# A change to a kernel

A Trainium2 kernel in Tile. Each change is traced through the code before it is run; then its result is given, and at the end why.

## The inputs

From the reference program:

~~~python
kernel_name = 'mk_adj_resnorm_d2_adj_512_ad221b'
def setup_inputs(seed: int = 0):
    np.random.seed(seed)
    _w = jnp.asarray
    def _rec_inputs():
        import jax
        import jax.numpy as jnp
        _gk = jax.random.key(seed)
        x = -0.0003929 + 0.9999 * jax.random.normal(jax.random.fold_in(_gk, 1), (64, 256, 512), jnp.float32)
        _w = (1.0 + jnp.arange(256, dtype=jnp.float32)) ** -0.5
        _w = _w / _w.mean()
        _pij = jnp.clip(0.125 * _w[:, None] * _w[None, :], 0.0, 1.0)
        _a = jax.random.uniform(jax.random.fold_in(_gk, 2), (64, 256, 256)) < _pij
        _a = jnp.logical_or(_a, jnp.swapaxes(_a, -1, -2))
        _a = jnp.logical_or(_a, jnp.eye(256, dtype=bool))
        _af = _a.astype(jnp.float32)
        _af = _af * jax.random.uniform(jax.random.fold_in(_gk, 3), (64, 256, 256), jnp.float32, 0.05, 1)
        adj = _af
        _nm = jnp.ones((64, 256), dtype=bool)
        nodemask = jnp.where(_nm, 1.0, 0.0).astype(jnp.float32)
        return x, adj, nodemask
    x, adj, nodemask = _rec_inputs()
    def _L0_gnn_setup():
        import jax, jax.numpy as jnp
        import numpy as np
        B, N, F_IN, F_HID, F_OUT = (32, 1024, 512, 512, 512)
        def _gcn_layer(x, adj, W, b):
            support = jnp.einsum('bnf,fh->bnh', x, W)
            return jnp.einsum('bnm,bmh->bnh', adj, support) + b
        key = jax.random.key(seed)
        ks = jax.random.split(key, 8)
        def xavier(k, fan_in, fan_out):
            bound = float(np.sqrt(6.0 / (fan_in + fan_out)))
            return jax.random.uniform(k, (fan_in, fan_out), jnp.float32, -bound, bound)
        return {'batch_graph': jax.random.normal(ks[0], (B, N, F_IN), jnp.float32), 'adj': jax.random.uniform(ks[1], (B, N, N), jnp.float32), 'W1': xavier(ks[2], F_IN, F_HID), 'b1': jnp.zeros((F_HID,), jnp.float32), 'W2': xavier(ks[3], F_HID, F_HID), 'b2': jnp.zeros((F_HID,), jnp.float32), 'W3': xavier(ks[4], F_HID, F_OUT), 'b3': jnp.zeros((F_OUT,), jnp.float32)}
    _L0_gnn_all = _L0_gnn_setup()
    _L0_gnn_in = {k: v for k, v in _L0_gnn_all.items() if k in ('W1', 'b1', 'W2', 'b2', 'W3', 'b3', )}
    del _L0_gnn_all
    def _L1_gnn_setup():
        import jax, jax.numpy as jnp
        import numpy as np
        B, N, IN_DIM, ATT_DIM = (2, 8192, 512, 512)
        key = jax.random.key(seed)
        k1, k2, k3, k4 = jax.random.split(key, 4)
        X = jax.random.normal(k1, (B, N, IN_DIM), dtype=jnp.float32)
        adj = jax.random.uniform(k2, (B, N, N), dtype=jnp.float32)
        mask = jnp.ones((B, N), dtype=jnp.float32)
        Wqk = jax.random.normal(k3, (IN_DIM, 2 * ATT_DIM), dtype=jnp.float32) / np.sqrt(IN_DIM)
        Wv = jax.random.normal(k4, (IN_DIM, IN_DIM), dtype=jnp.float32) / np.sqrt(IN_DIM)
        return {'X': X, 'adj': adj, 'mask': mask, 'Wqk': Wqk, 'Wv': Wv}
    _L1_gnn_all = _L1_gnn_setup()
    _L1_gnn_in = {k: v for k, v in _L1_gnn_all.items() if k in ('Wqk', 'Wv', )}
    del _L1_gnn_all
    return {
        "x": x,
        "adj": adj,
        "nodemask": nodemask,
        "L0_gnn_W1": _L0_gnn_in["W1"],
        "L0_gnn_b1": _L0_gnn_in["b1"],
        "L0_gnn_W2": _L0_gnn_in["W2"],
        "L0_gnn_b2": _L0_gnn_in["b2"],
        "L0_gnn_W3": _L0_gnn_in["W3"],
        "L0_gnn_b3": _L0_gnn_in["b3"],
        "L1_gnn_Wqk": _L1_gnn_in["Wqk"],
        "L1_gnn_Wv": _L1_gnn_in["Wv"],
    }
~~~

## The kernel

This version passes the check below.

~~~python
import math
from contextlib import ExitStack
import concourse.bass as bass
import concourse.tile as tile
from concourse import mybir
from concourse.masks import make_identity
from concourse._compat import with_exitstack
FP = mybir.dt.float32
AF = mybir.ActivationFunctionType
OP = mybir.AluOpType
AX = mybir.AxisListType
P = 128
PAIR = 2
G = PAIR
@with_exitstack
def gcn_then_graph_attention(ctx: ExitStack, tc: tile.TileContext, xT, xN, adjT, mask, W1, b1, W2, b2, W3, b3,
                             WqT, WkT, Wv, out):
    nc = tc.nc
    NPAIR = xT.shape[0]
    N, D = 256, 512
    NH, DC = N // P, D // P
    HD = D // 2
    EPS = 1e-5
    ISCALE = 1.0 / math.sqrt(D)
    KEYS = ("T1", "T2", "T3", "T4")
    const = ctx.enter_context(tc.tile_pool(name="const", bufs=1))
    pool = ctx.enter_context(tc.tile_pool(name="work", bufs=1))
    small = ctx.enter_context(tc.tile_pool(name="small", bufs=4))
    psum = ctx.enter_context(tc.tile_pool(name="psum", bufs=8, space=bass.MemoryType.PSUM))
    def bank(shape=(P, G, N)):
        return psum.tile(list(shape), FP, name="ps", tag="ps")
    def tmp():
        return pool.tile([P, D], FP, name="tmp", bufs=6)
    def add(o, a, b):
        nc.vector.tensor_tensor(o, a, b, op=OP.add)
    def padd(o, a, b, op=OP.add):
        nc.gpsimd.tensor_tensor(o, a, b, op=op)
    def load_xT(i):
        t = pool.tile([P, DC, G, N], FP, name="xT", bufs=1)
        nc.sync.dma_start(t, xT[i].rearrange("p (c g n) -> p c g n", c=DC, g=G))
        return [t[:, :2], t[:, 2:]]
    def load_adj(i):
        t = pool.tile([P, NH, G, N], FP, name="aT", bufs=2)
        nc.sync.dma_start(t, adjT[i].rearrange("p (k g n) -> p k g n", k=NH, g=G))
        return t
    def load_x(i):
        t = pool.tile([P, G, NH, D], FP, name="x", tag="x", bufs=1)
        nc.sync.dma_start(t, xN[i].rearrange("p (g h f) -> p g h f", g=G, h=NH))
        return t
    def b_sums(B, Ts, eng):
        sub = OP.subtract
        eng.tensor_tensor(Ts[0], B[1], B[0], op=sub)
        eng.tensor_tensor(Ts[1], B[3], Ts[0], op=sub)
        eng.tensor_tensor(Ts[2], B[3], B[1], op=sub)
        eng.tensor_tensor(Ts[3], B[2], Ts[1], op=sub)
    def halves(t, w):
        return t[:, :w], t[:, w:]
    def shaped(shape):
        t = tmp()
        return t.rearrange("p (a b) -> p a b", a=shape[1]) if len(shape) == 3 else t
    def seven(mm, shape, c11, c12, c21, c22, plus=None):
        x = bank(shape)
        mm(1, x, True)
        t1 = shaped(shape)
        nc.scalar.copy(t1, x)
        if plus is not None:
            padd(t1, t1, plus[0])
        yield
        v = bank(shape)
        mm(7, v, True)
        yield
        mm(6, x, False)
        u = shaped(shape)
        nc.scalar.copy(u, x)
        yield
        y = bank(shape)
        mm(2, y, True)
        c11(y, t1)
        yield
        mm(5, x, False)
        q = shaped(shape)
        nc.scalar.copy(q, x)
        if plus is not None:
            padd(q, q, plus[2])
            padd(u, u, plus[1])
        c22(v, q)
        yield
        mm(3, x, False)
        c12(x)
        yield
        mm(4, v, False)
        c21(v, u)
        yield
    def load_w(w, n):
        q = []
        for k in range(2):
            for j in range(2):
                if (k, j) == (0, 1):
                    t = tmp().rearrange("p (c f) -> p c f", c=2)
                else:
                    t = const.tile([P, 2, HD], FP, name=f"w{n}_{k}{j}")
                q.append(t)
                nc.sync.dma_start(t, w[k * HD:(k + 1) * HD, j * HD:(j + 1) * HD].rearrange("(c p) f -> p c f", p=P))
        ts = [const.tile([P, 2, HD], FP, name=f"w{n}_{s}") for s in KEYS]
        b_sums(q, ts, nc.vector)
        return {1: q[0], 2: q[2], 3: q[3], 4: ts[3], 5: ts[0], 6: ts[1], 7: ts[2]}
    xTs = load_xT(0)
    wl = [load_w(W1, 1)]
    aT0 = load_adj(0)
    bcol = []
    for n, b in ((1, b1), (2, b2)):
        t = const.tile([P, DC], FP, name=f"b{n}")
        nc.sync.dma_start(t, b)
        bcol.append(t)
    wl.append(load_w(W2, 2))
    wl.append(load_w(W3, 3))
    b3b = const.tile([P, D], FP, name="b3b")
    nc.sync.dma_start(b3b, b3.partition_broadcast(P))
    mask_t = const.tile([P, NH, NPAIR * G], FP, name="mask_t")
    nc.sync.dma_start(mask_t, mask.rearrange("p (h b) -> p h b", h=NH))
    mask_s = const.tile([P, NH, NPAIR * G], FP, name="mask_s")
    nc.vector.tensor_scalar(mask_s, mask_t, ISCALE, None, op0=OP.mult)
    ident = const.tile([P, P], FP, name="ident")
    make_identity(nc, ident)
    eps = const.tile([P, 1], FP, name="eps")
    nc.vector.memset(eps, EPS)
    mv = {}
    def make_m():
        qk = []
        for name, w in (("q", WqT), ("k", WkT)):
            qk.append([])
            for d in range(DC):
                if name == "k":
                    t = pool.tile([P, D], FP, name="wkT", tag="sup", bufs=7)
                elif d % 2 == 0:
                    two = pool.tile([P, 2, D], FP, name="wqT", tag="act", bufs=4)
                    t = two[:, 0]
                else:
                    t = two[:, 1]
                nc.sync.dma_start(t, w[d * P:(d + 1) * P, :])
                qk[-1].append(t)
        m = [pool.tile([P, 2, D], FP, name="m0", tag="v", bufs=2), const.tile([P, 2, D], FP, name="m1")]
        v0 = const.tile([P, 2, D], FP, name="v0")
        nc.sync.dma_start(v0, Wv[:HD].rearrange("(c p) f -> p c f", p=P))
        v1 = const.tile([P, 2, D], FP, name="v1")
        nc.sync.dma_start(v1, Wv[HD:].rearrange("(c p) f -> p c f", p=P))
        yield
        for f in range(DC):
            pt = bank((P, D))
            for d in range(DC):
                for j in range(DC):
                    nc.tensor.matmul(pt[:, j * P:(j + 1) * P], lhsT=qk[0][d][:, f * P:(f + 1) * P],
                                     rhs=qk[1][d][:, j * P:(j + 1) * P], start=(d == 0 and j == 0),
                                     stop=(d == DC - 1), skip_group_check=True)
            nc.scalar.copy(m[f // 2][:, f % 2, :], pt)
            yield
        ts = [const.tile([P, 2, D], FP, name=f"mv_{s}") for s in KEYS]
        b_sums((v0, m[0], v1, m[1]), ts, nc.gpsimd)
        mv.update({1: v0, 2: v1, 3: m[1], 4: ts[3], 5: ts[0], 6: ts[1], 7: ts[2]})
        yield
    def a_sums(blk, shape):
        S = [pool.tile(list(shape), FP, name="S", tag="S", bufs=6) for _ in range(4)]
        sub = OP.subtract
        padd(S[2], blk(0, 0), blk(1, 0), sub)
        padd(S[0], blk(1, 0), blk(1, 1))
        padd(S[1], S[0], blk(0, 0), sub)
        padd(S[3], blk(0, 1), S[1], sub)
        return {1: blk(0, 0), 2: blk(0, 1), 4: blk(1, 1), 5: S[0], 6: S[1], 7: S[2], 3: S[3]}
    def support(hT, w):
        src = a_sums(lambda h, k: hT[k][:, :, :, h * P:(h + 1) * P], (P, 2, G, P))
        C = [[pool.tile([P, G, HD], FP, name="sup", tag="sup", bufs=7) for _ in range(2)] for _ in range(2)]
        def mm(n, ps, first):
            for g in range(G):
                for c in range(2):
                    nc.tensor.matmul(ps[:, g], lhsT=src[n][:, c, g], rhs=w[n][:, c], start=(first and g == 0 and c == 0),
                                     stop=(g == G - 1 and c == 1), skip_group_check=True)
        yield from seven(mm, (P, G, HD), lambda y, t: add(C[0][0], y, t), lambda x: nc.scalar.copy(C[0][1], x),
                         lambda v, t: add(C[1][0], v, t), lambda v, t: add(C[1][1], v, t))
        return C
    def aggregate(C, aT, b):
        hT = [pool.tile([P, 2, G, N], FP, name="hT", tag="act", bufs=4) for _ in range(2)]
        for c in range(DC):
            ps = bank()
            for g in range(G):
                for k in range(NH):
                    nc.tensor.matmul(ps[:, g], lhsT=C[k][c // 2][:, g, (c % 2) * P:(c % 2 + 1) * P],
                                     rhs=aT[:, k, g], start=(g == 0 and k == 0), stop=(g == G - 1 and k == NH - 1),
                                     skip_group_check=True)
            nc.scalar.activation(hT[c // 2][:, c % 2], ps, AF.Relu, bias=b[:, c:c + 1])
            yield
        return hT
    def adj_sums(aT):
        S = pool.tile([P, 4, G, P], FP, name="aS", bufs=1)
        blk = lambda i, k: aT[:, k, :, i * P:(i + 1) * P]
        sub = OP.subtract
        padd(S[:, 0], blk(1, 0), blk(1, 1))
        padd(S[:, 1], S[:, 0], blk(0, 0), sub)
        padd(S[:, 2], blk(0, 0), blk(1, 0), sub)
        padd(S[:, 3], blk(0, 1), S[:, 1], sub)
        return {1: blk(0, 0), 2: blk(0, 1), 4: blk(1, 1), 5: S[:, 0], 6: S[:, 1], 7: S[:, 2], 3: S[:, 3]}
    def adj_times(aS, B, c11, c12, c21, c22, plus=None):
        Ts = [pool.tile([P, G, HD], FP, name="T", tag="T", bufs=4) for _ in range(4)]
        b_sums((B[0][0], B[0][1], B[1][0], B[1][1]), Ts, nc.gpsimd)
        mov = {1: B[0][0], 2: B[1][0], 3: B[1][1], 4: Ts[3], 5: Ts[0], 6: Ts[1], 7: Ts[2]}
        def mm(n, ps, first):
            for g in range(G):
                nc.tensor.matmul(ps[:, g], lhsT=aS[n][:, g], rhs=mov[n][:, g], start=(first and g == 0),
                                 stop=(g == G - 1), skip_group_check=True)
        yield from seven(mm, (P, G, HD), c11, c12, c21, c22, plus=plus)
    def stats(src):
        st = small.tile([P, NH, 6], FP, name="st")
        mvt = small.tile([P, NH, 2], FP, name="mv")
        for h in range(NH):
            nc.vector.bn_stats(st[:, h, :], src[:, h, :])
            nc.vector.bn_aggr(mvt[:, h, :], st[:, h, :])
        sd = small.tile([P, NH], FP, name="sd")
        nc.scalar.activation(sd, mvt[:, :, 1], AF.Sqrt, bias=eps)
        rs = small.tile([P, NH], FP, name="rs")
        nc.vector.reciprocal(rs, sd)
        return mvt, rs
    def layernorm(t):
        mvt, rs = stats(t)
        for h in range(NH):
            nc.vector.tensor_scalar(t[:, h, :], t[:, h, :], mvt[:, h, 0:1], rs[:, h:h + 1],
                                    op0=OP.subtract, op1=OP.mult)
    def softmax_rows(w):
        pw = bank((G, N))
        for h in range(NH):
            nc.tensor.transpose(pw[:, h * P:(h + 1) * P], w[:, h, :], ident)
        nmax = small.tile([G, 1], FP, name="nmax")
        nc.vector.tensor_reduce(nmax, pw, AX.X, OP.max, negate=True)
        e = small.tile([G, N], FP, name="e", bufs=1)
        tot = small.tile([G, 1], FP, name="tot")
        nc.scalar.activation(e, pw, AF.Exp, bias=nmax, accum_out=tot)
        rtot = small.tile([G, 1], FP, name="rtot")
        nc.vector.reciprocal(rtot, tot)
        sm = small.tile([G, N], FP, name="smx", bufs=1)
        nc.vector.tensor_scalar(sm, e, rtot, None, op0=OP.mult)
        return sm
    def softmax_cols(sm):
        ps = bank((P, NH, G))
        for h in range(NH):
            nc.tensor.transpose(ps[:, h, :], sm[:, h * P:(h + 1) * P], ident[:G, :G])
        s = small.tile([P, NH, G], FP, name="s", bufs=2)
        nc.vector.tensor_copy(s, ps)
        return s
    def front(i, hT, aT):
        C = yield from support(hT, wl[0])
        nxt = load_xT(i + 1) if i + 1 < NPAIR else None
        hT = yield from aggregate(C, aT, bcol[0])
        C = yield from support(hT, wl[1])
        hT = yield from aggregate(C, aT, bcol[1])
        return hT, nxt
    def back(i, hT, aT, prev):
        x = load_x(i)
        if prev is not None:
            sm = softmax_rows(prev[2])
        src = support(hT, wl[2])
        for _ in range(3):
            next(src)
            yield
        for g in range(G):
            for h in range(NH):
                padd(x[:, g, h, :], x[:, g, h, :], b3b)
        if prev is not None:
            s = softmax_cols(sm)
            for g in range(G):
                finish(i - 1, g, prev, s)
        C = yield from src
        aS = adj_sums(aT)
        r = pool.tile([P, G, NH, D], FP, name="r", bufs=1)
        xb = lambda h, j: x[:, :, h, j * HD:(j + 1) * HD]
        rb = lambda h, j: r[:, :, h, j * HD:(j + 1) * HD]
        yield from adj_times(aS, C, lambda y, t: add(rb(0, 0), y, t), lambda x: add(rb(0, 1), x, xb(0, 1)),
                             lambda v, t: add(rb(1, 0), v, t), lambda v, t: add(rb(1, 1), v, t),
                             plus=(xb(0, 0), xb(1, 0), xb(1, 1)))
        tr = pool.tile([P, 4, NH, 2, 32, 2, G], FP, name="tr", bufs=1)
        x1T = pool.tile([P, NH, 2, P, 2, G], FP, name="x1T", bufs=1)
        for g in range(G):
            layernorm(r[:, g])
            for h in range(NH):
                for k in range(2):
                    nc.vector.transpose(tr[:, :, h, k, :, :, g].rearrange("p q j c -> p c q j"),
                                        r[:, g, h, k * HD:(k + 1) * HD].rearrange("p (c q j) -> p c q j", c=2, q=4))
        for q in range(4):
            for a in range(4):
                nc.sync.dma_start(x1T[q * 32:(q + 1) * 32, :, :, a * 32:(a + 1) * 32].rearrange("p h k j c g -> p (h k) (j c g)"),
                                  tr[a * 32:(a + 1) * 32, q].rearrange("p h k j c g -> p (h k) (j c g)"))
        yield 8
        xm = pool.tile([P, G, NH, D], FP, name="xm", tag="x", bufs=1)
        for h in range(NH):
            for g in range(G):
                b = i * G + g
                nc.scalar.activation(xm[:, g, h, :], r[:, g, h, :], AF.Copy, scale=mask_t[:, h, b:b + 1])
        xmb = [[xm[:, :, h, j * HD:(j + 1) * HD] for j in range(2)] for h in range(2)]
        src = a_sums(lambda h, k: x1T[:, h, k], (P, P, 2, G))
        gt = pool.tile([P, NH, G, D], FP, name="gt", bufs=1)
        gb = lambda h, j: gt[:, h, :, j * HD:(j + 1) * HD]
        w = small.tile([P, NH, G], FP, name="w", bufs=2)
        vs = [None] * G
        def attention(g):
            b = i * G + g
            v = pool.tile([P, NH, D], FP, name="v", tag="v", bufs=2)
            def mm(n, ps, first):
                for c in range(2):
                    nc.tensor.matmul(ps, lhsT=src[n][:, :, c, g], rhs=mv[n][:, c], start=(first and c == 0),
                                     stop=(c == 1), skip_group_check=True)
            def score(y, h):
                prod = tmp()
                nc.vector.scalar_tensor_tensor(prod, y, mask_s[:, h, b:b + 1], gt[:, h, g, :], op0=OP.mult,
                                               op1=OP.mult, accum_out=w[:, h, g:g + 1])
            def c22(ps, t):
                y = tmp()
                add(y, ps, t)
                score(y, 1)
            vs[g] = v
            yield from seven(mm, (P, D), lambda y, t: add(v[:, 0, :], y, t), lambda x: score(x, 0),
                             lambda ps, t: add(v[:, 1, :], ps, t), c22)
        yield from adj_times(aS, xmb, lambda y, t: add(gb(0, 0), y, t), lambda x: nc.scalar.copy(gb(0, 1), x),
                             lambda v, t: add(gb(1, 0), v, t), lambda v, t: add(gb(1, 1), v, t))
        for g in range(G):
            yield from attention(g)
        return r, vs, w
    def finish(i, g, prev, s):
        r, vs, _ = prev
        for h in range(NH):
            nc.vector.scalar_tensor_tensor(vs[g][:, h, :], vs[g][:, h, :], s[:, h, g:g + 1], r[:, g, h, :],
                                           op0=OP.mult, op1=OP.add)
        layernorm(vs[g])
        nc.sync.dma_start(out[i, :, g * NH * D:(g + 1) * NH * D].rearrange("p (h f) -> p h f", h=NH), vs[g])
    def run(*gens):
        res = [None] * len(gens)
        live = {k: 0 for k in range(len(gens))}
        while live:
            k = min(live, key=live.get)
            try:
                hold = next(gens[k])
                live[k] += 1 + (hold or 0)
            except StopIteration as e:
                res[k] = e.value
                del live[k]
        return res
    aTs = aT0
    state = prev = None
    for i in range(NPAIR + 1):
        gens = []
        if i < NPAIR:
            aT = aT0 if i == 0 else load_adj(i)
            gens.append(front(i, xTs, aT))
        if i == 0:
            gens.append(make_m())
        else:
            gens.append(back(i - 1, state[0], state[1], prev))
        res = run(*gens)
        if i > 0:
            prev = res[-1]
        if i < NPAIR:
            hT, xTs = res[0]
            state = (hT, aT)
    sm = softmax_rows(prev[2])
    s = softmax_cols(sm)
    for g in range(G):
        finish(NPAIR - 1, g, prev, s)
def kernel(**inputs):
    import numpy as np
    import concourse.bacc as bacc
    from concourse.bass_utils import run_bass_kernel_spmd
    a = {k: np.asarray(v) for k, v in inputs.items()}
    B, N, D = a["x"].shape
    NP = B // PAIR
    x6 = a["x"].reshape(NP, PAIR, 2, P, D)
    aj = a["adj"].reshape(NP, PAIR, N, 2, P)
    D2 = a["L1_gnn_Wqk"].shape[1] // 2
    col = lambda b: b.reshape(D // P, P).T
    feeds = {
        "xT": a["x"].reshape(NP, PAIR, N, D // P, P).transpose(0, 4, 3, 1, 2).reshape(NP, P, -1),
        "xN": x6.transpose(0, 3, 1, 2, 4).reshape(NP, P, -1),
        "adjT": aj.transpose(0, 4, 3, 1, 2).reshape(NP, P, -1),
        "mask": a["nodemask"].reshape(B, 2, P).transpose(2, 1, 0).reshape(P, -1),
        "W1": a["L0_gnn_W1"], "b1": col(a["L0_gnn_b1"]), "W2": a["L0_gnn_W2"], "b2": col(a["L0_gnn_b2"]),
        "W3": a["L0_gnn_W3"], "b3": a["L0_gnn_b3"],
        "WqT": a["L1_gnn_Wqk"][:, :D2].T, "WkT": a["L1_gnn_Wqk"][:, D2:].T, "Wv": a["L1_gnn_Wv"],
    }
    nc = bacc.Bacc("TRN2", target_bir_lowering=False, num_devices=1)
    arrays, args = {}, []
    for name, v in feeds.items():
        v = np.ascontiguousarray(v)
        arrays[f"in_{name}"] = v
        args.append(nc.dram_tensor(f"in_{name}", v.shape, mybir.dt.from_np(v.dtype), kind="ExternalInput").ap())
    args.append(nc.dram_tensor("out_0", (NP, P, PAIR * 2 * D), FP, kind="ExternalOutput").ap())
    with tile.TileContext(nc) as tc:
        gcn_then_graph_attention(tc, *args)
    r = run_bass_kernel_spmd(nc, [arrays], core_ids=[0])
    o = r.results[0]["out_0"].reshape(NP, P, PAIR, 2, D)
    return np.ascontiguousarray(o.transpose(0, 2, 3, 1, 4).reshape(B, N, D))
~~~

## The check

Each version is built for the chip and then run in the instruction-level simulator with its race detector on. The run must end, and the outputs must be finite and agree with the reference within bounds. A version can fail by a data race, a semaphore race, a deadlock, NaN or inf, wrong values, a read of memory that it has not written, or a refusal by the build. The simulator fills memory that was never written with NaN and refuses most reads of bytes that still belong to an earlier tile. Tile gives a tile its slot at its first write; tiles of one tag take their slots in the order in which the code first writes them, while other ready work may be reordered; a deadlock over slots is found when the kernel is built.

## Change 1, to the kernel above

~~~diff
--- before.py
+++ after.py
@@ -25,8 +25,11 @@
     KEYS = ("T1", "T2", "T3", "T4")
     const = ctx.enter_context(tc.tile_pool(name="const", bufs=1))
     pool = ctx.enter_context(tc.tile_pool(name="work", bufs=1))
-    small = ctx.enter_context(tc.tile_pool(name="small", bufs=4))
+    small = ctx.enter_context(tc.tile_pool(name="small", bufs=2))
+    dram = ctx.enter_context(tc.tile_pool(name="dram", bufs=2, space=bass.MemoryType.DRAM))
     psum = ctx.enter_context(tc.tile_pool(name="psum", bufs=8, space=bass.MemoryType.PSUM))
+    E = mybir.EngineType
+    ctx.enter_context(tc.manual_schedule(engines={E.PE, E.DVE, E.Activation, E.Pool, E.SP}))
     def bank(shape=(P, G, N)):
         return psum.tile(list(shape), FP, name="ps", tag="ps")
     def tmp():
@@ -49,12 +52,10 @@
         return t
     def b_sums(B, Ts, eng):
         sub = OP.subtract
+        eng.tensor_tensor(Ts[2], B[3], B[1], op=sub)
         eng.tensor_tensor(Ts[0], B[1], B[0], op=sub)
         eng.tensor_tensor(Ts[1], B[3], Ts[0], op=sub)
-        eng.tensor_tensor(Ts[2], B[3], B[1], op=sub)
         eng.tensor_tensor(Ts[3], B[2], Ts[1], op=sub)
-    def halves(t, w):
-        return t[:, :w], t[:, w:]
     def shaped(shape):
         t = tmp()
         return t.rearrange("p (a b) -> p a b", a=shape[1]) if len(shape) == 3 else t
@@ -93,9 +94,9 @@
         yield
     def load_w(w, n):
         q = []
-        for k in range(2):
+        for k in (1, 0):
             for j in range(2):
-                if (k, j) == (0, 1):
+                if (k, j) == (1, 1):
                     t = tmp().rearrange("p (c f) -> p c f", c=2)
                 else:
                     t = const.tile([P, 2, HD], FP, name=f"w{n}_{k}{j}")
@@ -106,7 +107,7 @@
         return {1: q[0], 2: q[2], 3: q[3], 4: ts[3], 5: ts[0], 6: ts[1], 7: ts[2]}
     xTs = load_xT(0)
     wl = [load_w(W1, 1)]
-    aT0 = load_adj(0)
+    aTs = {0: load_adj(0)}
     bcol = []
     for n, b in ((1, b1), (2, b2)):
         t = const.tile([P, DC], FP, name=f"b{n}")
@@ -114,6 +115,7 @@
         bcol.append(t)
     wl.append(load_w(W2, 2))
     wl.append(load_w(W3, 3))
+    aTs[1] = load_adj(1)
     b3b = const.tile([P, D], FP, name="b3b")
     nc.sync.dma_start(b3b, b3.partition_broadcast(P))
     mask_t = const.tile([P, NH, NPAIR * G], FP, name="mask_t")
@@ -126,19 +128,12 @@
     nc.vector.memset(eps, EPS)
     mv = {}
     def make_m():
-        qk = []
-        for name, w in (("q", WqT), ("k", WkT)):
-            qk.append([])
-            for d in range(DC):
-                if name == "k":
-                    t = pool.tile([P, D], FP, name="wkT", tag="sup", bufs=7)
-                elif d % 2 == 0:
-                    two = pool.tile([P, 2, D], FP, name="wqT", tag="act", bufs=4)
-                    t = two[:, 0]
-                else:
-                    t = two[:, 1]
+        wq = pool.tile([P, DC, D], FP, name="wqT", tag="r", bufs=1)
+        qk = [[wq[:, d] for d in range(DC)],
+              [pool.tile([P, D], FP, name="wkT", tag="T", bufs=4) for _ in range(DC)]]
+        for d in range(DC):
+            for t, w in ((qk[0][d], WqT), (qk[1][d], WkT)):
                 nc.sync.dma_start(t, w[d * P:(d + 1) * P, :])
-                qk[-1].append(t)
         m = [pool.tile([P, 2, D], FP, name="m0", tag="v", bufs=2), const.tile([P, 2, D], FP, name="m1")]
         v0 = const.tile([P, 2, D], FP, name="v0")
         nc.sync.dma_start(v0, Wv[:HD].rearrange("(c p) f -> p c f", p=P))
@@ -158,16 +153,19 @@
         b_sums((v0, m[0], v1, m[1]), ts, nc.gpsimd)
         mv.update({1: v0, 2: v1, 3: m[1], 4: ts[3], 5: ts[0], 6: ts[1], 7: ts[2]})
         yield
-    def a_sums(blk, shape):
-        S = [pool.tile(list(shape), FP, name="S", tag="S", bufs=6) for _ in range(4)]
+    def a_sums(blk, part=None):
+        S = [pool.tile([P, 2, G, P], FP, name="S", tag="S", bufs=11) for _ in range(4)]
         sub = OP.subtract
-        padd(S[2], blk(0, 0), blk(1, 0), sub)
-        padd(S[0], blk(1, 0), blk(1, 1))
-        padd(S[1], S[0], blk(0, 0), sub)
-        padd(S[3], blk(0, 1), S[1], sub)
-        return {1: blk(0, 0), 2: blk(0, 1), 4: blk(1, 1), 5: S[0], 6: S[1], 7: S[2], 3: S[3]}
-    def support(hT, w):
-        src = a_sums(lambda h, k: hT[k][:, :, :, h * P:(h + 1) * P], (P, 2, G, P))
+        def first():
+            padd(S[2], blk(0, 0), blk(1, 0), sub)
+        def rest(n=3):
+            padd(S[0], blk(1, 0), blk(1, 1))
+            padd(S[1], S[0], blk(0, 0), sub)
+            padd(S[3], blk(0, 1), S[1], sub)
+        return {1: blk(0, 0), 2: blk(0, 1), 4: blk(1, 1), 5: S[0], 6: S[1], 7: S[2], 3: S[3]}, first, rest
+    def lower_first(hT):
+        return lambda h, k: hT[1 - k][:, :, :, h * P:(h + 1) * P]
+    def support(src, w):
         C = [[pool.tile([P, G, HD], FP, name="sup", tag="sup", bufs=7) for _ in range(2)] for _ in range(2)]
         def mm(n, ps, first):
             for g in range(G):
@@ -179,7 +177,8 @@
         return C
     def aggregate(C, aT, b):
         hT = [pool.tile([P, 2, G, N], FP, name="hT", tag="act", bufs=4) for _ in range(2)]
-        for c in range(DC):
+        src, first, rest = a_sums(lower_first(hT))
+        for c in (2, 3, 0, 1):
             ps = bank()
             for g in range(G):
                 for k in range(NH):
@@ -187,8 +186,12 @@
                                      rhs=aT[:, k, g], start=(g == 0 and k == 0), stop=(g == G - 1 and k == NH - 1),
                                      skip_group_check=True)
             nc.scalar.activation(hT[c // 2][:, c % 2], ps, AF.Relu, bias=b[:, c:c + 1])
+            if c == 3:
+                first()
+            if c == 1:
+                rest()
             yield
-        return hT
+        return src
     def adj_sums(aT):
         S = pool.tile([P, 4, G, P], FP, name="aS", bufs=1)
         blk = lambda i, k: aT[:, k, :, i * P:(i + 1) * P]
@@ -198,31 +201,27 @@
         padd(S[:, 2], blk(0, 0), blk(1, 0), sub)
         padd(S[:, 3], blk(0, 1), S[:, 1], sub)
         return {1: blk(0, 0), 2: blk(0, 1), 4: blk(1, 1), 5: S[:, 0], 6: S[:, 1], 7: S[:, 2], 3: S[:, 3]}
-    def adj_times(aS, B, c11, c12, c21, c22, plus=None):
+    def t_sums(B):
         Ts = [pool.tile([P, G, HD], FP, name="T", tag="T", bufs=4) for _ in range(4)]
         b_sums((B[0][0], B[0][1], B[1][0], B[1][1]), Ts, nc.gpsimd)
+        return Ts
+    def adj_times(aS, B, Ts, c11, c12, c21, c22, plus=None):
         mov = {1: B[0][0], 2: B[1][0], 3: B[1][1], 4: Ts[3], 5: Ts[0], 6: Ts[1], 7: Ts[2]}
         def mm(n, ps, first):
             for g in range(G):
                 nc.tensor.matmul(ps[:, g], lhsT=aS[n][:, g], rhs=mov[n][:, g], start=(first and g == 0),
                                  stop=(g == G - 1), skip_group_check=True)
         yield from seven(mm, (P, G, HD), c11, c12, c21, c22, plus=plus)
-    def stats(src):
-        st = small.tile([P, NH, 6], FP, name="st")
-        mvt = small.tile([P, NH, 2], FP, name="mv")
-        for h in range(NH):
-            nc.vector.bn_stats(st[:, h, :], src[:, h, :])
-            nc.vector.bn_aggr(mvt[:, h, :], st[:, h, :])
-        sd = small.tile([P, NH], FP, name="sd")
-        nc.scalar.activation(sd, mvt[:, :, 1], AF.Sqrt, bias=eps)
-        rs = small.tile([P, NH], FP, name="rs")
+    def row_stats(st, src):
+        nc.vector.bn_stats(st, src)
+    def inv_std(mvt):
+        sd = small.tile([P, NH, G], FP, name="sd")
+        nc.scalar.activation(sd, mvt[:, :, :, 1], AF.Sqrt, bias=eps)
+        rs = small.tile([P, NH, G], FP, name="rs")
         nc.vector.reciprocal(rs, sd)
-        return mvt, rs
-    def layernorm(t):
-        mvt, rs = stats(t)
-        for h in range(NH):
-            nc.vector.tensor_scalar(t[:, h, :], t[:, h, :], mvt[:, h, 0:1], rs[:, h:h + 1],
-                                    op0=OP.subtract, op1=OP.mult)
+        nb = small.tile([P, NH, G], FP, name="nb")
+        nc.vector.scalar_tensor_tensor(nb, mvt[:, :, :, 0], -1.0, rs, op0=OP.mult, op1=OP.mult)
+        return rs, nb
     def softmax_rows(w):
         pw = bank((G, N))
         for h in range(NH):
@@ -234,9 +233,8 @@
         nc.scalar.activation(e, pw, AF.Exp, bias=nmax, accum_out=tot)
         rtot = small.tile([G, 1], FP, name="rtot")
         nc.vector.reciprocal(rtot, tot)
-        sm = small.tile([G, N], FP, name="smx", bufs=1)
-        nc.vector.tensor_scalar(sm, e, rtot, None, op0=OP.mult)
-        return sm
+        nc.vector.tensor_scalar(e, e, rtot, None, op0=OP.mult)
+        return e
     def softmax_cols(sm):
         ps = bank((P, NH, G))
         for h in range(NH):
@@ -244,57 +242,75 @@
         s = small.tile([P, NH, G], FP, name="s", bufs=2)
         nc.vector.tensor_copy(s, ps)
         return s
-    def front(i, hT, aT):
-        C = yield from support(hT, wl[0])
+    def front(i, hT, src, aT):
+        C = yield from support(src, wl[0])
         nxt = load_xT(i + 1) if i + 1 < NPAIR else None
-        hT = yield from aggregate(C, aT, bcol[0])
-        C = yield from support(hT, wl[1])
-        hT = yield from aggregate(C, aT, bcol[1])
-        return hT, nxt
-    def back(i, hT, aT, prev):
+        src = yield from aggregate(C, aT, bcol[0])
+        C = yield from support(src, wl[1])
+        src = yield from aggregate(C, aT, bcol[1])
         x = load_x(i)
-        if prev is not None:
-            sm = softmax_rows(prev[2])
-        src = support(hT, wl[2])
-        for _ in range(3):
-            next(src)
-            yield
-        for g in range(G):
+        steps = support(src, wl[2])
+        next(steps)
+        yield
+        next(steps)
+        yield
+        aS = adj_sums(aT)
+        next(steps)
+        yield
+        for g in range(G):
+            next(steps)
             for h in range(NH):
                 padd(x[:, g, h, :], x[:, g, h, :], b3b)
-        if prev is not None:
-            s = softmax_cols(sm)
-            for g in range(G):
-                finish(i - 1, g, prev, s)
-        C = yield from src
-        aS = adj_sums(aT)
+            yield
+        nS = None
+        if nxt is not None:
+            nS, first, rest = a_sums(lower_first(nxt))
+            first()
+            rest()
+        C = yield from steps
+        return C, aS, x, nxt, nS
+    def back(i, C, aS, x):
+        Ts = t_sums(C)
         r = pool.tile([P, G, NH, D], FP, name="r", bufs=1)
         xb = lambda h, j: x[:, :, h, j * HD:(j + 1) * HD]
         rb = lambda h, j: r[:, :, h, j * HD:(j + 1) * HD]
-        yield from adj_times(aS, C, lambda y, t: add(rb(0, 0), y, t), lambda x: add(rb(0, 1), x, xb(0, 1)),
-                             lambda v, t: add(rb(1, 0), v, t), lambda v, t: add(rb(1, 1), v, t),
+        st = small.tile([P, NH, G, 6], FP, name="st")
+        mvt = small.tile([P, NH, G, 2], FP, name="mvt")
+        def block(o, a, b, h=None):
+            add(o, a, b)
+            if h is not None:
+                for g in range(G):
+                    nc.vector.bn_stats(st[:, h, g], r[:, g, h, :])
+                for g in range(G):
+                    nc.vector.bn_aggr(mvt[:, h, g], st[:, h, g])
+        yield from adj_times(aS, C, Ts, lambda y, t: add(rb(0, 0), y, t), lambda x: block(rb(0, 1), x, xb(0, 1), 0),
+                             lambda v, t: block(rb(1, 0), v, t, 1), lambda v, t: add(rb(1, 1), v, t),
                              plus=(xb(0, 0), xb(1, 0), xb(1, 1)))
-        tr = pool.tile([P, 4, NH, 2, 32, 2, G], FP, name="tr", bufs=1)
-        x1T = pool.tile([P, NH, 2, P, 2, G], FP, name="x1T", bufs=1)
-        for g in range(G):
-            layernorm(r[:, g])
-            for h in range(NH):
-                for k in range(2):
-                    nc.vector.transpose(tr[:, :, h, k, :, :, g].rearrange("p q j c -> p c q j"),
-                                        r[:, g, h, k * HD:(k + 1) * HD].rearrange("p (c q j) -> p c q j", c=2, q=4))
-        for q in range(4):
-            for a in range(4):
-                nc.sync.dma_start(x1T[q * 32:(q + 1) * 32, :, :, a * 32:(a + 1) * 32].rearrange("p h k j c g -> p (h k) (j c g)"),
-                                  tr[a * 32:(a + 1) * 32, q].rearrange("p h k j c g -> p (h k) (j c g)"))
-        yield 8
+        rs, nb = inv_std(mvt)
+        b = i * G
+        mrs = small.tile([P, NH, G], FP, name="mrs")
+        nc.vector.tensor_tensor(mrs, rs, mask_t[:, :, b:b + G], op=OP.mult)
+        mnb = small.tile([P, NH, G], FP, name="mnb")
+        nc.vector.tensor_tensor(mnb, nb, mask_t[:, :, b:b + G], op=OP.mult)
         xm = pool.tile([P, G, NH, D], FP, name="xm", tag="x", bufs=1)
+        tr = pool.tile([P, 4, 32, NH, 2, 2, G], FP, name="tr", tag="gt", bufs=1)
+        x1T = pool.tile([P, P, NH, 2, 2, G], FP, name="x1T", bufs=1)
         for h in range(NH):
             for g in range(G):
-                b = i * G + g
-                nc.scalar.activation(xm[:, g, h, :], r[:, g, h, :], AF.Copy, scale=mask_t[:, h, b:b + 1])
+                nc.scalar.activation(xm[:, g, h, :], r[:, g, h, :], AF.Identity, scale=mrs[:, h, g:g + 1],
+                                     bias=mnb[:, h, g:g + 1])
+                nc.vector.tensor_scalar(r[:, g, h, :], r[:, g, h, :], rs[:, h, g:g + 1], nb[:, h, g:g + 1],
+                                        op0=OP.mult, op1=OP.add)
+                for k in range(2):
+                    nc.vector.transpose(tr[:, :, :, h, k, :, g].rearrange("p q j c -> p c q j"),
+                                        r[:, g, h, k * HD:(k + 1) * HD].rearrange("p (c q j) -> p c q j", c=2, q=4))
+        via = dram.tile([4, P, D], FP, name="via")
+        nc.sync.dma_start(via.rearrange("q p e -> p q e"), tr.rearrange("p q j h k c g -> p q (j h k c g)"))
+        for q in range(4):
+            nc.sync.dma_start(x1T[q * 32:(q + 1) * 32].rearrange("p (a j) h k c g -> p a (j h k c g)", a=4),
+                              via[q].rearrange("(a i) e -> i a e", a=4))
         xmb = [[xm[:, :, h, j * HD:(j + 1) * HD] for j in range(2)] for h in range(2)]
-        src = a_sums(lambda h, k: x1T[:, h, k], (P, P, 2, G))
-        gt = pool.tile([P, NH, G, D], FP, name="gt", bufs=1)
+        gt = pool.tile([P, NH, G, D], FP, name="gt", tag="gt", bufs=1)
         gb = lambda h, j: gt[:, h, :, j * HD:(j + 1) * HD]
         w = small.tile([P, NH, G], FP, name="w", bufs=2)
         vs = [None] * G
@@ -303,64 +319,89 @@
             v = pool.tile([P, NH, D], FP, name="v", tag="v", bufs=2)
             def mm(n, ps, first):
                 for c in range(2):
-                    nc.tensor.matmul(ps, lhsT=src[n][:, :, c, g], rhs=mv[n][:, c], start=(first and c == 0),
+                    nc.tensor.matmul(ps, lhsT=src[n][:, c, g], rhs=mv[n][:, c], start=(first and c == 0),
                                      stop=(c == 1), skip_group_check=True)
             def score(y, h):
-                prod = tmp()
-                nc.vector.scalar_tensor_tensor(prod, y, mask_s[:, h, b:b + 1], gt[:, h, g, :], op0=OP.mult,
+                nc.vector.scalar_tensor_tensor(y, y, mask_s[:, h, b:b + 1], gt[:, h, g, :], op0=OP.mult,
                                                op1=OP.mult, accum_out=w[:, h, g:g + 1])
             def c22(ps, t):
-                y = tmp()
-                add(y, ps, t)
-                score(y, 1)
+                add(t, ps, t)
+                score(t, 1)
             vs[g] = v
             yield from seven(mm, (P, D), lambda y, t: add(v[:, 0, :], y, t), lambda x: score(x, 0),
                              lambda ps, t: add(v[:, 1, :], ps, t), c22)
-        yield from adj_times(aS, xmb, lambda y, t: add(gb(0, 0), y, t), lambda x: nc.scalar.copy(gb(0, 1), x),
+        yield from adj_times(aS, xmb, t_sums(xmb), lambda y, t: add(gb(0, 0), y, t), lambda x: nc.scalar.copy(gb(0, 1), x),
                              lambda v, t: add(gb(1, 0), v, t), lambda v, t: add(gb(1, 1), v, t))
+        if i + 2 < NPAIR:
+            aTs[i + 2] = load_adj(i + 2)
+        src, first, rest = a_sums(lambda h, k: x1T[:, :, h, k].rearrange("p n c g -> p c g n"))
+        first()
+        rest()
         for g in range(G):
             yield from attention(g)
         return r, vs, w
-    def finish(i, g, prev, s):
-        r, vs, _ = prev
-        for h in range(NH):
-            nc.vector.scalar_tensor_tensor(vs[g][:, h, :], vs[g][:, h, :], s[:, h, g:g + 1], r[:, g, h, :],
-                                           op0=OP.mult, op1=OP.add)
-        layernorm(vs[g])
-        nc.sync.dma_start(out[i, :, g * NH * D:(g + 1) * NH * D].rearrange("p (h f) -> p h f", h=NH), vs[g])
-    def run(*gens):
-        res = [None] * len(gens)
-        live = {k: 0 for k in range(len(gens))}
-        while live:
-            k = min(live, key=live.get)
-            try:
-                hold = next(gens[k])
-                live[k] += 1 + (hold or 0)
-            except StopIteration as e:
-                res[k] = e.value
-                del live[k]
+    def finish(i, prev):
+        r, vs, w = prev
+        sm = softmax_rows(w)
+        yield
+        s = softmax_cols(sm)
+        for g in range(G):
+            for h in range(NH):
+                nc.vector.scalar_tensor_tensor(vs[g][:, h, :], vs[g][:, h, :], s[:, h, g:g + 1], r[:, g, h, :],
+                                               op0=OP.mult, op1=OP.add)
+        yield
+        st = small.tile([P, NH, G, 6], FP, name="st")
+        mvt = small.tile([P, NH, G, 2], FP, name="mvt")
+        for g in range(G):
+            for h in range(NH):
+                nc.vector.bn_stats(st[:, h, g], vs[g][:, h, :])
+                yield
+        for g in range(G):
+            for h in range(NH):
+                nc.vector.bn_aggr(mvt[:, h, g], st[:, h, g])
+        rs, nb = inv_std(mvt)
+        yield
+        for g in range(G):
+            for h in range(NH):
+                nc.scalar.activation(vs[g][:, h, :], vs[g][:, h, :], AF.Identity, scale=rs[:, h, g:g + 1],
+                                     bias=nb[:, h, g:g + 1])
+                yield
+            nc.sync.dma_start(out[i, :, g * NH * D:(g + 1) * NH * D].rearrange("p (h f) -> p h f", h=NH), vs[g])
+    ORDER = ("F E F" + " B F" + " B F E" + " B F E" * 5 + " F E" * 3 + " B F E" + " B F E" * 3 + " B F" * 3 +
+             (" B F" * 2 + " B" + " B F" * 3 + " B") * 2)
+    def run(order, **gens):
+        res = {}
+        for k in order + "".join(k for k in "FBE") * 60:
+            if k in gens and k not in res:
+                try:
+                    next(gens[k])
+                except StopIteration as e:
+                    res[k] = e.value
+        assert len(res) == len(gens)
         return res
-    aTs = aT0
     state = prev = None
+    xS, first, rest = a_sums(lower_first(xTs))
+    first()
+    rest()
     for i in range(NPAIR + 1):
-        gens = []
+        gens = {}
         if i < NPAIR:
-            aT = aT0 if i == 0 else load_adj(i)
-            gens.append(front(i, xTs, aT))
+            aT = aTs[i]
+            gens["F"] = front(i, xTs, xS, aT)
         if i == 0:
-            gens.append(make_m())
+            gens["B"] = make_m()
         else:
-            gens.append(back(i - 1, state[0], state[1], prev))
-        res = run(*gens)
+            gens["B"] = back(i - 1, *state)
+        if prev is not None:
+            gens["E"] = finish(i - 2, prev)
+        res = run(ORDER.replace(" ", "") if i else "FB" * 6, **gens)
         if i > 0:
-            prev = res[-1]
+            prev = res["B"]
         if i < NPAIR:
-            hT, xTs = res[0]
-            state = (hT, aT)
-    sm = softmax_rows(prev[2])
-    s = softmax_cols(sm)
-    for g in range(G):
-        finish(NPAIR - 1, g, prev, s)
+            C, aS, x, xTs, xS = res["F"]
+            state = (C, aS, x)
+    for _ in finish(NPAIR - 1, prev):
+        pass
 def kernel(**inputs):
     import numpy as np
     import concourse.bacc as bacc
~~~

### Trace

1. Hunks in order.
- Pools: `small` goes from 4 to 2 bufs, a DRAM pool appears, and `tc.manual_schedule` fixes the order on five engines.
- `b_sums`: `Ts[2]` is computed first.
- `load_w`: k runs (1, 0), and the temporary is now block (1,1).
- `aTs` becomes a dict, with `load_adj(1)` issued early.
- `make_m`: Wq moves to tag `r`, Wk to tag `T`.
- `a_sums`: split into `first`/`rest`, S bufs 11; `lower_first` swaps the k halves.
- `aggregate`: c order (2,3,0,1), returns sums.
- Layernorm: becomes rs/nb. Softmax works in place.
- `front`: takes over support 3, `adj_sums`, `load_x` and the next `a_sums`.
- `back`: stats in the blocks, `tr` in tag `gt`, a DRAM bounce `via`, scores in place.
- `finish`: becomes a generator; `ORDER` and `run` interleave F, B and E.

2. Does the swapped W order still give the same product? The list q is now [W10, W11, W00, W01]. `{1: q[0], 2: q[2], 3: q[3]...}` leaves out only q[1], which is W11, the `tmp` one. The row halves of W are exchanged, and `hT[1 - k]` exchanges the column halves of the left operand. All three supports take their source from `lower_first` (xS/nS and both aggregates), so the sum over k is unchanged. Attention's own `a_sums` is unswapped, as are v0 and v1.

3. Are sums read before hT is written? `first()` after c==3 reads `blk(0,0)` and `blk(1,0)`, which are hT[1], written at c=2 and c=3. `rest()` after c==1 reads hT[0], written at c=0 and c=1. Each follows its ACT writes in the code.

4. The transposition through DRAM. The DVE works in 32x32 blocks, so tr[32a+j', q, i', h, k, c, g] = r[32a+i', k·256+c·128+q·32+j']. `via[q, p, e]` copies tr[p, q, e], with e = 32·2·2·2·2 = 512 = D. Then x1T[32q+i, 32a+j, ...] = via[q, 32a+i, (j...)], which puts feature 32q+i at node 32a+j. That matches the old layout with dims reordered. The reader `x1T[:, :, h, k].rearrange("p n c g -> p c g n")` yields [P,2,G,P], the S shape, and `src[n][:, c, g]` is [P,128] with step 16 elements. SBUF partitions stay in dim 0 on both sides. The DRAM read after the write rests on Tile's tracking of tile accesses, since `via` is a pool tile; the Trainium skill says two DMAs are not ordered without a completion wait, and Tile generates that wait.

5. With fixed engine order, a slot deadlock needs a first write that precedes in code the release of the tile it replaces. Count steps.
- F: F1-7 support 1, F8-11 aggregate, F12-18 support 2, F19-22 aggregate, F23 `load_x` and support 3, F25 `adj_sums`, F28 next sums, F30 end.
- B: B1-7 first `adj_times`, B8-14 normalise/transposes and second one, B15-28 attention.
- E: E1 rows, E2 columns and reads of r, E3-6 bn_stats, E7 aggr, E8-11 activations, E12 last DMA.
- `ORDER`: F1 E1 F2, B1 F3, B2 F4 E2, B3..B7 with F5..F9 and E3..E7, F10-12 with E8-10, B8 F13 E11, B9 F14 E12, B10-14 to F19, B15 F20, B16 F21, B17, B18 F22, B19 F23, ... B22 F25.

6. Tag `r`, one slot: the old r is last read at E2, and the new one is first written at B4 by c11. In loop 1 the former holder is wq, finished in loop 0. No cycle.

7. Tag `x`, one slot: x(i-1) is last read in B6 (`block(rb(0,1), x, xb(0,1), 0)`). xm is written in B8 and last read by matmul 3 in B13. `load_x(i)` is F23, after B19. Had F23 preceded B8, xm would have waited on an x freed only in the next loop; the printed order avoids that. In loop 0 there is no B user of x.

8. Other single slots. `aS`: old last read B13, new written F25 after B22. `gt`: tr is written in B8 and stored by DMA there, gt is first written B11, last read B28, then next loop's B8. `x1T`: B8 to B28. `xT`: reload at F8 after support 1's F7. `aT`, two slots: `load_adj(i+2)` at B15 follows the last use of aT(i) at B14. `v`: the out DMAs end at E12, and new v is first written B18.

9. Multi-slot tags. S: at F28 only S[3] of support 3 is outstanding, plus 4 of nS and 4 of attention, 9 of 11. `sup`: at F4 the old C[0][0] and C[0][1] are finished with at B1, so 2 + 4 = 6 of 7. `T`: second `t_sums` in B8 follows matmul 4 in B7. `tmp`: two per `seven`, 4 of 6. PSUM: 3 + 3 + 1 of 8. `small` with 2: st is written by finish at E3 and back at B6; mvt B6 and E7; rs/nb E7 and B8. Two of each are live at most.

10. Does SBUF hold it? Const: weights 43008, b1/b2 64, b3b 2048, masks 1024, ident 512, eps 32, m1/v0/v1/mv 28672, giving 75360. Work in KiB: xT 8, aT 8, x 8, tmp 12, sup 14, act 16, v 8, S 22, aS 4, T 8, r 8, gt 8, x1T 8, total 132, or 135168 bytes. Small: e 1024, st 192, eleven other tags at 64, total 1920. The sum is 212448 against about 212,800, with 32-byte padding. It fits by about 400 bytes. The passing version sums to 211680. Space that helpers such as `make_identity` might take is not printed.

11. Values in `back`. bn_stats for h=0 runs at step 6, after rb(0,0) at step 4 and rb(0,1) just written. For h=1 it runs at step 7, after rb(1,1) at step 5 and rb(1,0). nb = -mean·rs, so r·rs + nb is the layernorm. xm uses mrs and mnb, the same scaled by the mask, and ACT reads r before DVE overwrites it, a tracked WAR dependency.

12. Are the in-place scores legal? `score(x, 0)` writes fp32 to PSUM with one PSUM tensor input, which the Trainium skill allows on VectorE. x is not accumulated into after matmul 3. `add(t, ps, t)` leaves ps (bank v) intact for matmul 4. bn and activation operands are SBUF fp32; Pool touches only SBUF.

13. Loop ends. Loop 0 runs `make_m` and F, with the tail "FBE"*60 covering F30. `finish(i - 2, prev)` starts in loop 2 with pair 0. The last loop runs B for pair 31 and E for pair 30, and the closing call handles pair 31. `aTs[i]` exists for each i below 32.

14. No fault found. The riskiest access is xm and x sharing one slot under fixed order, closed by the `ORDER` string placing B13 before F23. The remaining doubts are the margin of about 400 bytes and the unseen `manual_schedule`. The forecast is a pass.

Verdict before the run: it passes the check (chance of passing: 83 in 100).

### Result

The version passed the check.

## Why change 1 passed

A near version deadlocked:

~~~text
DeadlockException: Deadlock detected!
Tile aT_474 (needed by I-475, InstDMACopy from kernel.py::47) is waiting for a slot of tag 'aT' (without tag= or offset=, a tile's tag is its name) of pool 'work' (bufs=2); all of that tag's slots are held by aT_148, aT_89.
Tile gt_650 (needed by I-692, InstTensorTensor from kernel.py::38) is waiting for a slot of tag 'gt' (without tag= or offset=, a tile's tag is its name) of pool 'work' (bufs=1); all of that tag's slots are held by tr_626.
If the tiles on a line above must be live at the same time, raise bufs= for their tag or give some of them another tag.
  line 436, in kernel: with tile.TileContext(nc) as tc:
~~~

From that version to this one (the hunks that bear on the fault; 3 others are left out):

~~~diff
--- before.py
+++ after.py
@@ -108,5 +108,5 @@
     xTs = load_xT(0)
     wl = [load_w(W1, 1)]
-    aT0 = load_adj(0)
+    aTs = {0: load_adj(0)}
     bcol = []
     for n, b in ((1, b1), (2, b2)):
@@ -116,4 +116,5 @@
     wl.append(load_w(W2, 2))
     wl.append(load_w(W3, 3))
+    aTs[1] = load_adj(1)
     b3b = const.tile([P, D], FP, name="b3b")
     nc.sync.dma_start(b3b, b3.partition_broadcast(P))
@@ -337,4 +333,6 @@
         yield from adj_times(aS, xmb, t_sums(xmb), lambda y, t: add(gb(0, 0), y, t), lambda x: nc.scalar.copy(gb(0, 1), x),
                              lambda v, t: add(gb(1, 0), v, t), lambda v, t: add(gb(1, 1), v, t))
+        if i + 2 < NPAIR:
+            aTs[i + 2] = load_adj(i + 2)
         src, first, rest = a_sums(lambda h, k: x1T[:, :, h, k].rearrange("p n c g -> p c g n"))
         first()
@@ -386,15 +384,13 @@
     first()
     rest()
-    aT_next = aT0
     for i in range(NPAIR + 1):
         gens = {}
         if i < NPAIR:
-            aT = aT_next
-            aT_next = load_adj(i + 1) if i + 1 < NPAIR else None
+            aT = aTs[i]
             gens["F"] = front(i, xTs, xS, aT)
         if i == 0:
             gens["B"] = make_m()
         else:
-            gens["B"] = back(i - 1, *state, None)
+            gens["B"] = back(i - 1, *state)
         if prev is not None:
             gens["E"] = finish(i - 2, prev)
~~~

The easiest place to break is the adjacency prefetch. `aT` has two slots, and `manual_schedule` fixes the order on SP, so an `aT` DMA that waits for a slot holds back every later SP DMA.

This version calls `aTs[i + 2] = load_adj(i + 2)` only after the second `adj_times`. Its last product (mm 4, `blk(1,1)`) is then already issued. The SP store of `tr` into `via` also precedes it, so nothing the load waits for stands behind it.

The near version called `load_adj(i + 1)` at the top of each loop. In loop 1 that is likely `aT_474`, waiting while `aT_89` and `aT_148` hold the slots. The first of these is still read by both `adj_times` of `back(0)`. The second `adj_times` must write `gt_650`, whose slot `tr_626` holds until its SP store, and that store is queued behind the stalled load. The message names both waits; the SP link comes from the code.

The rule, from the message and code: in a fixed order, a load must not stand before the DMAs on the same engine that its slot's release needs.

The starting kernel also loads at the loop top, but it calls `load_adj(i)`, not `load_adj(i + 1)`: the slot it takes was that of pair i - 2, whose last readers, in `back(i - 2)`, stand in the loop before. There also no manual order pinned SP, and `tr` had its own tag.

On a chip. No chip run of this version is shown, and a pass in the simulator leaves that open.

The trace in hindsight. The forecast was right. Step 8 decided it: `load_adj(i+2)` at B15 follows the last use of aT(i) at B14, and `tr` is stored in B8 before `gt` is written in B11. It never states that SP order joins the two.

Step 4 gives `src[n][:, c, g]` "step 16 elements", true only for n = 1, 2, 4; the S tiles have step 1. Step 8: gt "last read B28" is false; `score(x, 0)` of the second attention is step 6, B27. Step 9: "4 of attention" at F28 is too many; B26 precedes F28, so products 7, 6 and 5 of the second attention are issued and only its S[3] is outstanding, which makes 6 of 11, not 9. Step 12: "activation operands are SBUF fp32" is not true of the Relu in `aggregate` and the Exp in `softmax_rows`, which read PSUM; ScalarE may do so.

The byte totals 212448 and 211680 recount. The pass settles the margin of about 400 bytes, and the doubt about `manual_schedule` for the checker.

To carry over. When a prefetch is moved under a fixed engine order, list the DMAs queued behind it on the same engine and check that the release of the slot it waits for needs none of them, including through a shared tag such as `gt`.
